# A change to a kernel

A Trainium2 kernel in raw Bass. Each change is traced through the code before it is run; then its result is given, and at the end why.

## The reference

~~~python
import numpy as np
import jax
import jax.numpy as jnp
def _softmax(x, axis=-1):
    return jax.nn.softmax(x, axis=axis)
def _gelu(x):
    return jax.nn.gelu(x, approximate=True)
def _silu(x):
    return jax.nn.silu(x)
def _sigmoid(x):
    return jax.nn.sigmoid(x)
def _layernorm(x, axis=-1, eps=1e-05):
    m = jnp.mean(x, axis=axis, keepdims=True)
    v = jnp.var(x, axis=axis, keepdims=True)
    return (x - m) / jnp.sqrt(v + eps)
def _scatter_add(tgt, idx, src, axis=0):
    return tgt.at[idx].add(src)
def _segment_sum(src, seg, n):
    return jax.ops.segment_sum(src, seg, n)
kernel_name = 'mk_seq_postln_d1_jaxref_r8_7b13cb'
def setup_inputs(seed: int=0):
    np.random.seed(seed)
    _w = jnp.asarray
    def _L0_attn_setup():
        import jax, jax.numpy as jnp
        import numpy as np
        B, S, HID = (1, 256, 512)
        NH, NKV = (32, 8)
        HD = HID // NH
        GROUPS = NH // NKV
        ROPE_THETA = 10000.0
        def _rope_cos_sin(seq_len, head_dim, dtype=jnp.float32):
            inv_freq = 1.0 / ROPE_THETA ** (jnp.arange(0, head_dim, 2, dtype=jnp.float32) / head_dim)
            t = jnp.arange(seq_len, dtype=jnp.float32)
            freqs = jnp.outer(t, inv_freq)
            emb = jnp.concatenate([freqs, freqs], axis=-1)
            return (jnp.cos(emb).astype(dtype), jnp.sin(emb).astype(dtype))
        def _rotate_half(x):
            x1, x2 = jnp.split(x, 2, axis=-1)
            return jnp.concatenate([-x2, x1], axis=-1)
        def _apply_rope(x, cos, sin):
            return x * cos[None, None] + _rotate_half(x) * sin[None, None]
        key = jax.random.key(seed)
        k1, k2, k3, k4, k5 = jax.random.split(key, 5)
        return {'hidden_states': jax.random.normal(k1, (B, S, HID), jnp.float32), 'Wq': jax.random.normal(k2, (NH * HD, HID), jnp.float32) * 0.02, 'Wk': jax.random.normal(k3, (NKV * HD, HID), jnp.float32) * 0.02, 'Wv': jax.random.normal(k4, (NKV * HD, HID), jnp.float32) * 0.02, 'Wo': jax.random.normal(k5, (HID, NH * HD), jnp.float32) * 0.02}
    _L0_attn_in = _L0_attn_setup()
    def _L0_ffn_setup():
        import jax, jax.numpy as jnp
        import numpy as np
        HID, INTER = (512, 1792)
        B, S = (2, 256)
        def _binary_diff_weight(w, base):
            d = w - base
            coeff = jnp.mean(jnp.abs(d))
            return base + coeff * jnp.sign(d)
        key = jax.random.key(seed)
        ks = jax.random.split(key, 7)
        return {'hidden_states': jax.random.normal(ks[0], (B, S, HID), dtype=jnp.float32), 'w1': jax.random.normal(ks[1], (INTER, HID), dtype=jnp.float32) * 0.02, 'mean_w1': jax.random.normal(ks[2], (INTER, HID), dtype=jnp.float32) * 0.02, 'w2': jax.random.normal(ks[3], (HID, INTER), dtype=jnp.float32) * 0.02, 'mean_w2': jax.random.normal(ks[4], (HID, INTER), dtype=jnp.float32) * 0.02, 'w3': jax.random.normal(ks[5], (INTER, HID), dtype=jnp.float32) * 0.02, 'mean_w3': jax.random.normal(ks[6], (INTER, HID), dtype=jnp.float32) * 0.02}
    _L0_ffn_in = _L0_ffn_setup()
    _d = {'L0_attn_hidden_states': _L0_attn_in['hidden_states'], 'L0_attn_Wq': _L0_attn_in['Wq'], 'L0_attn_Wk': _L0_attn_in['Wk'], 'L0_attn_Wv': _L0_attn_in['Wv'], 'L0_attn_Wo': _L0_attn_in['Wo'], 'L0_ffn_w1': _L0_ffn_in['w1'], 'L0_ffn_mean_w1': _L0_ffn_in['mean_w1'], 'L0_ffn_w2': _L0_ffn_in['w2'], 'L0_ffn_mean_w2': _L0_ffn_in['mean_w2'], 'L0_ffn_w3': _L0_ffn_in['w3'], 'L0_ffn_mean_w3': _L0_ffn_in['mean_w3']}
    _x0 = _d['L0_attn_hidden_states']
    _d['L0_attn_hidden_states'] = jax.random.normal(jax.random.fold_in(jax.random.key(seed), 1), (4, 512, 512), dtype=_x0.dtype)
    del _x0
    return _d
def reference(L0_attn_hidden_states, L0_attn_Wq, L0_attn_Wk, L0_attn_Wv, L0_attn_Wo, L0_ffn_w1, L0_ffn_mean_w1, L0_ffn_w2, L0_ffn_mean_w2, L0_ffn_w3, L0_ffn_mean_w3):
    def _L0_attn_ref(hidden_states, Wq, Wk, Wv, Wo):
        import jax, jax.numpy as jnp
        import numpy as np
        B, S, HID = (1, 256, 512)
        NH, NKV = (32, 8)
        HD = HID // NH
        GROUPS = NH // NKV
        ROPE_THETA = 10000.0
        def _rope_cos_sin(seq_len, head_dim, dtype=jnp.float32):
            inv_freq = 1.0 / ROPE_THETA ** (jnp.arange(0, head_dim, 2, dtype=jnp.float32) / head_dim)
            t = jnp.arange(seq_len, dtype=jnp.float32)
            freqs = jnp.outer(t, inv_freq)
            emb = jnp.concatenate([freqs, freqs], axis=-1)
            return (jnp.cos(emb).astype(dtype), jnp.sin(emb).astype(dtype))
        def _rotate_half(x):
            x1, x2 = jnp.split(x, 2, axis=-1)
            return jnp.concatenate([-x2, x1], axis=-1)
        def _apply_rope(x, cos, sin):
            return x * cos[None, None] + _rotate_half(x) * sin[None, None]
        bsz, q_len, _ = hidden_states.shape
        q = (hidden_states @ Wq.T).reshape(bsz, q_len, NH, HD).transpose(0, 2, 1, 3)
        k = (hidden_states @ Wk.T).reshape(bsz, q_len, NKV, HD).transpose(0, 2, 1, 3)
        v = (hidden_states @ Wv.T).reshape(bsz, q_len, NKV, HD).transpose(0, 2, 1, 3)
        cos, sin = _rope_cos_sin(q_len, HD, hidden_states.dtype)
        q = _apply_rope(q, cos, sin)
        k = _apply_rope(k, cos, sin)
        k = jnp.repeat(k, GROUPS, axis=1)
        v = jnp.repeat(v, GROUPS, axis=1)
        scale = 1.0 / jnp.sqrt(jnp.asarray(HD, hidden_states.dtype))
        logits = jnp.einsum('bhqd,bhkd->bhqk', q, k) * scale
        causal = jnp.tril(jnp.ones((q_len, q_len), dtype=bool))
        logits = jnp.where(causal[None, None], logits, jnp.finfo(logits.dtype).min)
        attn = jax.nn.softmax(logits, axis=-1)
        out = jnp.einsum('bhqk,bhkd->bhqd', attn, v)
        out = out.transpose(0, 2, 1, 3).reshape(bsz, q_len, NH * HD)
        return out @ Wo.T
    def _L0_ffn_ref(hidden_states, w1, mean_w1, w2, mean_w2, w3, mean_w3):
        import jax, jax.numpy as jnp
        import numpy as np
        HID, INTER = (512, 1792)
        B, S = (2, 256)
        def _binary_diff_weight(w, base):
            d = w - base
            coeff = jnp.mean(jnp.abs(d))
            return base + coeff * jnp.sign(d)
        W1 = _binary_diff_weight(w1, mean_w1)
        W2 = _binary_diff_weight(w2, mean_w2)
        W3 = _binary_diff_weight(w3, mean_w3)
        gate = jnp.einsum('bsh,ih->bsi', hidden_states, W1)
        up = jnp.einsum('bsh,ih->bsi', hidden_states, W3)
        h = jax.nn.silu(gate) * up
        return jnp.einsum('bsi,hi->bsh', h, W2)
    x = L0_attn_hidden_states
    x = _layernorm(x + _L0_attn_ref(x, L0_attn_Wq, L0_attn_Wk, L0_attn_Wv, L0_attn_Wo), axis=-1)
    x = _layernorm(x + _L0_ffn_ref(x, L0_ffn_w1, L0_ffn_mean_w1, L0_ffn_w2, L0_ffn_mean_w2, L0_ffn_w3, L0_ffn_mean_w3), axis=-1)
    return x
_drawn_inputs = setup_inputs
def setup_inputs(seed=0):
    import zlib
    import numpy as np
    out = dict(_drawn_inputs(seed))
    spreads = {}
    factors = {'L0_attn_Wq': 8.0, 'L0_attn_Wk': 8.0}
    for name, (base, spread) in spreads.items():
        noise = np.random.default_rng([zlib.crc32(name.encode()), seed]).standard_normal(out[name].shape)
        drawn = base * np.exp(spread * noise) if base else spread * noise
        out[name] = jnp.asarray(drawn.astype(out[name].dtype))
    for name, factor in factors.items():
        out[name] = (out[name] * factor).astype(out[name].dtype)
    return out
~~~

## The kernel

This version passes the check below. Parts that the changes do not touch are left out, as marked.

~~~python
from contextlib import ExitStack
import numpy as np
import concourse.bass as bass
from concourse import mybir
F32 = mybir.dt.float32
F32R = mybir.dt.float32r
BF16 = mybir.dt.bfloat16
ALU = mybir.AluOpType
ACT = mybir.ActivationFunctionType
AX_X = mybir.AxisListType.X
P = 128
B, S, D = 4, 512, 512
NH, NKV, HD = 32, 8, 16
GH = NH // NKV
F = 1792
KT = D // P
QT = S // P
NT = F // P
SCALE = float(HD) ** -0.5
EPS = 1e-5
MASKED = -3.0e38
ROWS = 6 * HD
Q_PARTS = (0, 0, 1, 1, 0, 2)
K_PARTS = (0, 1, 0, 1, 2, 0)
U1 = [(0, 0, 4), (1, 0, 2), (1, 2, 2)] + [(t, h, 1) for t in (2, 3) for h in range(GH)]
U2 = [(t, h, 1) for t in (0, 1) for h in range(GH)] + [(2, 0, 2), (2, 2, 2), (3, 0, 4)]
NU = len(U1)
LAST2 = [max(n for n, u in enumerate(U2) if u[0] == t) for t in range(QT)]
LAG = 2
NCO = NT
V_TILE, K_TILE = 5, 4
PROJECT = {0: (V_TILE, "cur"), 1: (2, "cur"), 2: (3, "cur"), 4: (0, "nxt"), 5: (K_TILE, "nxt"), 6: (1, "nxt")}
PROJECT_AT = (3, 5, 7, 8)
TURN = {1: 0, 3: 1}
ROPES = {1: 3, 2: 4, 4: 5, 5: 6, 6: 7}
SPLIT_X = {(2, 10): (0, 1), (3, 9): (2,), (3, 10): (3,)}
FIRST = ((K_TILE, 0), (0, 1), (1, 2))
N_ROPE = 5
OUT_STEP = 4
def uses(prev, cur, nxt):
    have, order = {"prev": prev, "cur": cur, "nxt": nxt}, []
    for st in range(NKV):
# ... lines 43 to 46 left out
        if st in PROJECT and have[PROJECT[st][1]]:
            order.append(("project", st))
        if st in TURN and cur:
# ... lines 50 to 53 left out
class Section:
    def __init__(self, b, prev, cur, nxt):
        self.b, self.prev, self.cur, self.nxt = b, prev, cur, nxt
        self.uses = uses(prev, cur, nxt)
        first, full = len(uses(False, True, True)), len(uses(True, True, True))
        if prev and cur and nxt:
            self.g0, self.parity = b * full + (len(FIRST) + first - full), (len(FIRST) + first) % 2
        else:
            self.g0 = len(FIRST) + (first + 2 * full if prev else 0) + (0 if cur else len(uses(True, True, False)))
            self.parity = self.g0 % 2
        assert full % 2 == 0
    def has(self, who):
        return {"prev": self.prev, "cur": self.cur, "nxt": self.nxt}[who]
    def use(self, what, st):
        n = self.uses.get((what, st))
        return None if n is None else (self.g0 + n, (self.parity + n) % 2)
    def behind(self, st, lag):
        g = st - lag
        if g >= 0:
            return (self.b * NKV + g, g) if self.cur else None
        return (self.b * NKV + g, g + NKV) if self.prev else None
    def tile(self, st, lag):
        g = self.behind(st, lag)
        if g is None or g[1] % 2 == 0:
            return None
        d = st - lag
        j = (d - 1) // 2
        return (self.b * KT + j, j % KT, self.b + j // KT)
def split_tile(sec, st):
    k = {0: 0, 1: 1, 3: 2, 4: 3}.get(st)
    return None if k is None or not sec.prev else ((sec.b - 1) * KT + k, k)
class Run:
    def __init__(self, eng, section):
        self.eng, self.section = eng, section
BANKS_P1, BANK_P2, BANK_O, BANK_G = (0, 1, 5), 2, 4, 6
def hold(eng, semaphore, value, passed):
    eng.wait_ge(semaphore, value)
    if not isinstance(value, int):
        eng.sem_inc(passed, 1)
def layer(nc, xt, x, wqkv, wo, wall, cos, sin, ident, identf, mask, out):
    with ExitStack() as top:
        def sem(name):
            return top.enter_context(nc.semaphore(name))
# ... lines 97 to 99 left out
        ready0 = sem("ready0")
# ... lines 101 to 104 left out
        g_done = sem("g_done")
# ... lines 106 to 115 left out
        p1_free = sem("p1_free")
        max_split = sem("max_split")
        max_part = sem("max_part")
        max_in = sem("max_in")
        p2_done = sem("p2_done")
        exped = sem("exped")
        pv_done = sem("pv_done")
        o_out = sem("o_out")
        o_kept = sem("o_kept")
        o_in = [sem(f"o_in{i}") for i in range(4)]
        den_in = sem("den_in")
        den_inv = sem("den_inv")
        inv_kept = sem("inv_kept")
# ... lines 129 to 140 left out
        coef_ps = sem("coef_ps")
# ... lines 142 to 162 left out
        PS = top.enter_context(nc.psum_tensor("PS", [P, 8, 512], F32))
        y = top.enter_context(nc.sbuf_tensor("y", [P, B * QT, D], F32))
        idf = top.enter_context(nc.sbuf_tensor("idf", [P, P], F32))
        asum = top.enter_context(nc.sbuf_tensor("asum", [P, 3, NCO], F32))
        few = top.enter_context(nc.sbuf_tensor("few", [P, 6, QT], F32))
        csum, coef, sd, mean, shift, rs = (few[:, n] for n in range(6))
        onesf = top.enter_context(nc.sbuf_tensor("onesf", [P, P], F32))
        bnst = top.enter_context(nc.sbuf_tensor("bnst", [P, QT, 6], F32))
        mv = top.enter_context(nc.sbuf_tensor("mv", [P, QT, 2], F32))
        BANK_Y = 4
        PAIRS = NT // 2
        UNITS = 2 * B
        def turn_bank(n):
            return n % 2 + (2 if n >= (B - 1) * KT else 0)
        o_dram = nc.dram_tensor("o_dram", (KT, 2 * GH, 2 * HD, S), F32, kind="Internal").ap()
        inv_dram = nc.dram_tensor("inv_dram", (KT, 2 * GH, S), F32, kind="Internal").ap()
        k_dram = nc.dram_tensor("k_dram", (3, HD, NKV, S), BF16, kind="Internal").ap()
        with ExitStack() as ctx:
            def sb(name, shape, dt):
                return ctx.enter_context(nc.sbuf_tensor(name, shape, dt))
            NC = NH * HD + 2 * NKV * HD
            NM = 3 * GH * QT
            woH, woL = sb("woH", [P, KT, D], F32R), sb("woL", [P, KT, D], F32R)
            idb, mk = sb("idb", [P, P], BF16), sb("mk", [P, P], BF16)
            Oe = sb("Oe", [P, S], F32)
            Oc = sb("Oc", [P, KT, S], F32)
            den, inv = sb("den", [P, 2 * GH * S // P], F32), sb("inv", [P, 2 * GH * S // P], F32)
            Inv = sb("Inv", [P, S], F32)
            OH, OL = sb("OH", [P, KT, S], F32R), sb("OL", [P, KT, S], F32R)
            negM = sb("negM", [P, 2, GH, QT], F32)
            mp_all = sb("mp", [P, P], BF16)
            mp = mp_all[:, 0:NM].rearrange("p (a h t) -> p a h t", a=3, h=GH)
            mT = sb("mT", [NM, P], BF16)
            with ExitStack() as first:
                def sb1(name, shape, dt):
                    return first.enter_context(nc.sbuf_tensor(name, shape, dt))
                wqH, wqL = sb1("wqH", [P, KT, NC], F32R), sb1("wqL", [P, KT, NC], F32R)
# ... lines 200 to 208 left out
                V = sb1("V", [P, QT, NKV, 2 * HD], F32)
            XH, XL = sb("XH", [P, KT, B, S], F32R), sb("XL", [P, KT, B, S], F32R)
# ... lines 211 to 221 left out
            raw_o = raw[:, Q0 + KT * NC:].rearrange("p (k n) -> p k n", k=KT)
            def g_bank(parity):
                return PS[:, BANK_G + parity, :]
            def sections(run):
                run.section(Section(0, False, True, True))
                for b in range(1, B - 1):
                    run.section(Section(b, True, True, True))
                run.section(Section(B - 1, True, True, False))
                run.section(Section(B, True, False, False))
            with nc.Block() as block:
                @block.sync
                def _(sp):
                    for k in range(KT):
                        if k < 2:
                            sp.dma_start(xraw[:, k], xt[0, :, k, :]).then_inc(xt_in[k], 16)
                        sp.dma_start(raw_q[:, k], wqkv[:, k]).then_inc(wq_in[k], 16)
                    for k in range(2, KT):
                        sp.wait_ge(xsplit, k - 1)
                        sp.dma_start(xraw[:, k % 2, :], xt[0, :, k, :]).then_inc(xt_in[k % 2], 16)
                    for dst, src in ((cs[:], cos), (sn[:], sin), (idb[:], ident), (mk[:], mask), (idf[:], identf),
                                     (raw_o, wo)):
                        sp.dma_start(dst, src).then_inc(raw_in, 16)
                    def load(i, par):
                        for t in range(3):
                            sp.dma_start(Wr[par][:, t], wall[t, i]).then_inc(w_in[par], 16)
                    def load_xt(b, k):
                        hold(sp, xsplit, b * KT + k - 1, passed)
                        sp.dma_start(xraw[:, k % 2, :], xt[b, :, k, :]).then_inc(xt_in[k % 2], 16)
                    def load_co(b, c):
                        hold(sp, co_abs, b * NCO + c + 1, passed)
                        sp.dma_start(co[:, c % 2], wall[b, c]).then_inc(co_in[c % 2], 16)
                    def stack_q(i, r, part, done):
                        hold(sp, done, r + 1, passed)
                        for n in range(6):
                            if Q_PARTS[n] == part:
                                sp.dma_start(Qs[HD * n:HD * (n + 1), 8 * i:8 * i + 8, :],
                                             parts[:, part, :]).then_inc(q_in[i], 16)
                    def keep_k(r, part, done):
                        hold(sp, done, r + 1, passed)
                        sp.dma_start(k_dram[part], parts[:, part, :]).then_inc(k_kept, 16)
                    def stack_k(b, half):
                        hold(sp, k_kept, b * 48, passed)
                        h = slice(4 * half, 4 * half + 4)
                        for n in range(6):
                            sp.dma_start(Ks[HD * n:HD * (n + 1), h, :], k_dram[K_PARTS[n], :, h, :]).then_inc(k_in[half], 16)
                    def stacks(tile, b, r, part):
                        done = (hi_out, mid_out, lo_out)[part]
                        if tile == K_TILE and isinstance(r, int) and r == 0:
                            sp.wait_ge(done, 1)
                            for n in range(6):
                                if K_PARTS[n] == part:
                                    sp.dma_start(Ks[HD * n:HD * (n + 1), :, :], parts[:, part, :]).then_inc(k_in[0], 16)
                        elif tile == K_TILE:
                            keep_k(r, part, done)
# ... lines 276 to 279 left out
                    def section(sec):
                        b = sec.b
                        for st in range(NKV):
                            if not sec.cur and st == 0:
                                sp.wait_ge(p2_done, (B * NKV - 2) * NU)
                                load(0, 0)
                            if sec.nxt and st < NCO // 2:
# ... lines 287 to 314 left out
                            t = sec.tile(st, 4)
# ... lines 316 to 325 left out
                            t = sec.tile(st, 3)
# ... lines 327 to 337 left out
                            t = sec.tile(st, 4)
# ... lines 339 to 362 left out
                def _(pool):
                    def weight_diff(it, par):
                        pool.wait_ge(w_in[par], (it + 1) * 48)
                        for t in range(3):
                            w = Wr[par][:, t]
                            pool.tensor_tensor(w[:, 0], w[:, 0], w[:, 1], ALU.subtract).then_inc(w_diff, 1)
                    def split_max(g):
                        m = negM[:, g[1] % 2]
                        hold(pool, max_in, g[0] * 16 + 16, passed)
                        hold(pool, p1_free, g[0] * NU + NU + 3, passed)
                        pool.tensor_copy(mp[:, 0], m).then_inc(max_part, 1)
                        pool.wait_ge(max_part, g[0] * 3 + 1)
                        pool.tensor_tensor(m, m, mp[:, 0], ALU.subtract).then_inc(max_part, 1)
                        hold(pool, max_part, g[0] * 3 + 2, passed)
                        pool.tensor_copy(mp[:, 1], m).then_inc(max_part, 1)
                        pool.wait_ge(max_part, g[0] * 3 + 3)
                        pool.tensor_tensor(mp[:, 2], m, mp[:, 1], ALU.subtract).then_inc(max_split, 1)
                    def rope_add(r, n):
                        pool.wait_ge(g_free, n + 3)
                        pool.tensor_tensor(rp[:, 0], rp[:, 0], rp[:, 1], ALU.add).then_inc(added, 1)
                    def remainder(r):
                        pool.wait_ge(hi_out, r + 1)
                        pool.tensor_tensor(rp[:, 1], rp[:, 0], parts[:, 0], ALU.subtract).then_inc(rest, 1)
                    def low(r):
                        pool.wait_ge(mid_out, r + 1)
                        pool.tensor_tensor(parts[:, 2], rp[:, 1], parts[:, 1], ALU.subtract).then_inc(lo_out, 1)
                    def split_x(b, k):
                        pool.wait_ge(xhigh, b * KT + k + 1)
                        pool.tensor_tensor(xL[:, k], xraw[:, k % 2], xH[:, k].bitcast(F32), ALU.subtract
                                           ).then_inc(xsplit, 1)
                    def diff(b, c):
                        pool.wait_ge(co_in[c % 2], (b * (NCO // 2) + c // 2 + 1) * 16)
                        pool.tensor_tensor(co[:, c % 2, 0], co[:, c % 2, 0], co[:, c % 2, 1],
                                           ALU.subtract).then_inc(co_diff, 1)
                    def section(sec):
                        b = sec.b
                        for st in range(NKV):
# ... lines 400 to 404 left out
                            if mine:
                                rope_add(r, sec.use("project", ps)[0])
                            if mine:
                                remainder(r)
                            if sec.nxt and st < NCO // 2:
                                diff(b, 2 * st)
                            t = sec.tile(st, 5)
                            if t:
                                pool.wait_ge(o_in[t[1]], t[2] * 16 + 16)
                                pool.wait_ge(inv_in, t[0] * 16 + 16)
                                o = Oc[:, t[1], :]
                                pool.tensor_tensor(o, o, Inv[:], ALU.mult).then_inc(o_norm, 1)
                            if mine:
# ... lines 418 to 422 left out
                                pool.wait_ge(o_high, t[0] + 1)
                                pool.tensor_tensor(OL[:, t[1]], Oc[:, t[1]], OH[:, t[1]].bitcast(F32), ALU.subtract
                                                   ).then_inc(o_split, 1)
                            if sec.nxt and st in (2, 3):
                                split_x(b + 1, 2 * st - 4)
                                split_x(b + 1, 2 * st - 3)
                            if not sec.cur and st in (0, 4):
                                weight_diff(0, st // 4)
                        if sec.prev:
                            pool.wait_ge(std_out, b)
                            pool.tensor_tensor(shift[:], mean[:], rs[:], ALU.mult).then_inc(shift_out, 1)
                    for k in range(KT):
                        split_x(0, k)
                    sections(Run(pool, section))
                    with pool.Fori(1, PAIRS) as it:
                        weight_diff(it, 0)
                        weight_diff(it, 1)
                    for b in range(B):
# ... lines 441 to 443 left out
                def _(act):
                    def sign(n3, par, t):
                        act.wait_ge(w_diff, n3 + t + 1)
                        act.activation(Wr[par][:, t, 0], Wr[par][:, t, 0], ACT.Sign).then_inc(w_sign, 1)
                    def sigmoid(n, par):
                        act.wait_ge(gu_done, n * 2 + 1)
                        act.wait_ge(h_out, n + 1)
                        act.activation(sg[:, par], PS[:, 2 * par, :], ACT.Sigmoid).then_inc(sig_out, 1)
                    def std(b):
                        act.wait_ge(var2_out, b + 1)
                        act.activation(rs[:], sd[:], ACT.Sqrt).then_inc(std2_out, 1)
                        act.wait_ge(shift2_out, b + 1)
                        for t in range(QT if b < B - 1 else 2):
                            yt = y[:, b * QT + t, :]
                            act.activation(yt, yt, ACT.Identity, bias=shift[:, t:t + 1], scale=rs[:, t:t + 1]
                                           ).then_inc(normed, 1)
                    def pair(it, first, last):
                        for u in range(UNITS):
                            i, b = u // B, u % B
# ... lines 463 to 472 left out
                    def turned_high(n):
                        act.wait_ge(t_done, n + 1)
                        act.activation(XH[:, n % KT, n // KT, :], PS[:, turn_bank(n), :], ACT.Copy).then_inc(t_high, 1)
                    def begin_ffn():
                        sigmoid(0, 0)
                        sigmoid(1, 1)
                    def high(r):
                        act.wait_ge(added, r + 1)
                        act.activation(parts[:, 0], rp[:, 0], ACT.Copy).then_inc(hi_out, 1)
                    def middle(r):
                        act.wait_ge(rest, r + 1)
                        act.activation(parts[:, 1], rp[:, 1], ACT.Copy).then_inc(mid_out, 1)
                    def exp_unit(g, n):
                        t, h, m = U2[n]
                        w = S - P * t
                        act.wait_ge(p2_done, g[0] * NU + n + 1)
                        if h == 0:
                            act.wait_ge(pv_done, g[0] * QT + t + 1)
                        act.activation(Pt[t][:, h:h + m, :],
                                       PS[:, BANK_P2 + (g[1] * NU + n) % 2, 0:m * w].rearrange("p (m w) -> p m w", m=m),
                                       ACT.Exp, scale=SCALE).then_inc(exped, 1)
                    def o_copy(g):
                        act.wait_ge(pv_done, g[0] * QT + 2 * QT)
                        act.wait_ge(o_kept, g[0] * 16 + 16)
                        act.activation(Oe[:], PS[:, BANK_O, :], ACT.Copy).then_inc(o_out, 1)
                    def abs_sum(b, c):
                        act.wait_ge(co_diff, b * NCO + c + 1)
                        act.activation(co[:, c % 2, 1], co[:, c % 2, 0], ACT.Abs,
                                       accum_out=asum[:, b, c:c + 1]).then_inc(co_abs, 1)
# ... lines 502 to 564 left out
                def _(dve):
                    flinks = [0, 0]
                    def flink(ins):
                        ins.then_inc(fchain, 1)
                        flinks[1] += 1
                        return flinks[0] + flinks[1]
                    def weights(n3, par, t):
                        dve.wait_ge(w_sign, n3 + t + 1)
                        w = Wr[par][:, t]
                        a = flink(dve.scalar_tensor_tensor(out=w[:, 0], in0=w[:, 0], scalar=coef[:, t:t + 1],
                                                          in1=w[:, 1], op0=ALU.mult, op1=ALU.add))
                        dve.wait_ge(fchain, a)
                        a = flink(dve.tensor_copy(WH[par][:, t], w[:, 0]))
                        dve.wait_ge(fchain, a)
                        dve.tensor_tensor(WL[par][:, t], w[:, 0], WH[par][:, t].bitcast(F32),
                                          ALU.subtract).then_inc(w_out, 1)
                    def silu(n, par):
                        dve.wait_ge(sig_out, n + 1)
                        a = flink(dve.tensor_tensor(hb[:], PS[:, 2 * par, :], sg[:, par], ALU.mult))
                        dve.wait_ge(fchain, a)
                        dve.wait_ge(gu_done, n * 2 + 2)
                        a = flink(dve.tensor_tensor(hf[:], PS[:, 2 * par + 1, :], hb[:], ALU.mult))
                        dve.wait_ge(fchain, a)
                        a = flink(dve.tensor_copy(hH[:, par], hf[:]))
                        dve.wait_ge(fchain, a)
                        dve.tensor_tensor(hL[:, par], hf[:], hH[:, par].bitcast(F32), ALU.subtract).then_inc(h_out, 1)
                    def accumulate(n, b):
                        for t in range(QT):
                            yt = y[:, b * QT + t, :]
                            dve.wait_ge(y_done, n * QT + t + 1)
                            dve.wait_ge(y_free, n * QT + t + 1)
                            dve.tensor_tensor(yt, PS[:, BANK_Y + t, :], yt, ALU.add).then_inc(y_free, 1)
# ... lines 597 to 635 left out
                    FCH_PAIR = 3 * UNITS + 2 * 6
                    FCH_START = 1 + 2 * 3 + 3 + FCH_PAIR
                    def turned_low(n):
                        dve.wait_ge(t_high, n + 1)
                        dve.tensor_tensor(XL[:, n % KT, n // KT, :], PS[:, turn_bank(n), :],
                                          XH[:, n % KT, n // KT, :].bitcast(F32), ALU.subtract).then_inc(t_out, 1)
                    def coefficients():
                        dve.wait_ge(co_abs, 3 * NCO + 2)
                        flink(dve.tensor_reduce(csum[:, 0:3], asum[:], AX_X, ALU.add))
                    def means():
                        dve.wait_ge(coef_ps, 1)
                        dve.tensor_scalar(coef[:, 0:3], PS[:, 0, 0:3], 1.0 / (F * D), None, ALU.mult).then_inc(coef_out, 1)
                        dve.wait_ge(coef_out, 1)
                    def begin_ffn():
                        weights(0, 0, 2)
                        silu(0, 0)
                        silu(1, 1)
                    links = [0, 0]
                    def link(ins):
                        ins.then_inc(chain, 1)
                        links[1] += 1
                        return links[0] + links[1]
                    def high_x(b, k):
                        dve.wait_ge(xt_in[k % 2], (b * 2 + k // 2 + 1) * 16)
                        dve.tensor_copy(xH[:, k, :], xraw[:, k % 2, :]).then_inc(xhigh, 1)
                    def rope_products(r, use, i):
                        ps, half = g_bank(use[1]), P // 2
                        if i == 0:
                            dve.wait_ge(g_done, use[0] + 1)
                            if not isinstance(r, int) or r:
                                dve.wait_ge(lo_out, r)
                            dve.tensor_tensor(rp[:, 0], ps, cs[:], ALU.mult)
                        elif i == 1:
                            dve.tensor_tensor(rp[0:half, 1], ps[half:P, :], sn[0:half, :], ALU.mult)
                        else:
                            dve.tensor_tensor(rp[half:P, 1], ps[0:half, :], sn[half:P, :], ALU.mult).then_inc(g_free, 1)
                    def maxima(g, n):
                        t, h, m = U1[n]
                        w = P * (t + 1)
                        dve.wait_ge(p1_done, g[0] * NU + n + 1)
                        dve.tensor_reduce(negM[:, g[1] % 2, h:h + m, t],
                                          PS[:, BANKS_P1[(g[1] * NU + n) % 3], 0:m * w].rearrange("p (m w) -> p m w", m=m),
                                          AX_X, ALU.max, negate=True).then_inc(p1_free, 1)
                    def max_copy(g, use):
                        dve.wait_ge(g_done, use[0] + 1)
                        dve.wait_ge(max_in, g[0] * 16 + 16)
                        dve.tensor_copy(mT[:], g_bank(use[1]).bitcast(BF16)[0:NM, 0:P]).then_inc(g_free, 1)
                    def turn_copy(half, use):
                        dve.wait_ge(g_done, use[0] + 1)
                        dve.tensor_copy(V[:, :, 4 * half:4 * half + 4, 0:HD],
                                        g_bank(use[1])[:, 0:2 * P].rearrange("p (t h d) -> p t h d", t=QT, d=HD)
                                        ).then_inc(g_free, 1)
                    def add_out(b, t, use):
                        yt = y[:, b * QT + t, :]
                        if t == 0:
                            dve.wait_ge(xn_in, B * 16)
                        dve.wait_ge(g_done, use[0] + 1)
                        dve.tensor_tensor(yt, g_bank(use[1]), yt, ALU.add).then_inc(g_free, 1)
                    def statistics(b, t, use):
                        yt = y[:, b * QT + t, :]
                        hold(dve, g_free, use[0] + 3, passed)
                        a = link(dve.bn_stats(bnst[:, t], yt))
                        hold(dve, chain, a, passed)
                        a = link(dve.bn_aggr(mv[:, t], bnst[:, t]))
                        if t == QT - 1:
                            dve.wait_ge(chain, a)
                            dve.tensor_scalar(mean[:], mv[:, :, 0], -1.0, None, ALU.mult)
                            a = link(dve.tensor_scalar(sd[:], mv[:, :, 1], EPS, None, ALU.add))
                            dve.wait_ge(chain, a)
                            dve.reciprocal(sd[:], sd[:]).then_inc(var_out, 1)
                    def first_tile(r, n):
                        for i in range(3):
                            rope_products(r, (n, n % 2), i)
                        dve.wait_ge(g_free, n + 3)
                        dve.tensor_tensor(rp[:, 0], rp[:, 0], rp[:, 1], ALU.add).then_inc(added, 1)
                        dve.wait_ge(hi_out, r + 1)
                        dve.tensor_tensor(rp[:, 1], rp[:, 0], parts[:, 0], ALU.subtract).then_inc(rest, 1)
                        dve.wait_ge(mid_out, r + 1)
                        dve.tensor_tensor(parts[:, 2], rp[:, 1], parts[:, 1], ALU.subtract).then_inc(lo_out, 1)
                    CH_SECTION = 2 * QT + 1
                    CH_FIRST = 2 * KT
                    def section(sec):
# ... lines 718 to 723 left out
                        for st in range(NKV):
                            g = (b * NKV + st, st) if sec.cur else None
                            t = sec.tile(st, 4)
                            for n in range(NU):
# ... lines 728 to 743 left out
                                if n == 4 and t:
                                    dve.wait_ge(den_in, t[0] * 16 + 16)
                                    dve.wait_ge(o_norm, t[0] + 1)
                                    dve.reciprocal(inv[:], den[:]).then_inc(den_inv, 1)
                                if not sec.cur and st < 2 and n in (2, 4, 6, 8):
                                    turned_low(4 * st + n // 2 - 1)
# ... lines 750 to 761 left out
                                if n == 9 and use and st not in ROPES:
                                    dve.wait_ge(g_done, use[0] + 1)
                                    dve.tensor_copy(vT[:], g_bank(use[1])).then_inc(g_free, 1)
                            if not sec.cur and st == 0:
                                coefficients()
# ... lines 767 to 778 left out
                                    yt = y[:, (b - 1) * QT + t, :]
                                    dve.tensor_scalar(yt, yt, mv[:, t, 0:1], rs[:, t:t + 1], ALU.subtract,
                                                      ALU.mult).then_inc(x1_out, 1)
                        assert not full or links[1] == CH_SECTION
                    dve.memset(V[:], 1.0).then_inc(ready0, 1)
                    dve.memset(Ks[:], 1.0).then_inc(ready0, 1)
                    dve.memset(mp_all[:], 0.0).then_inc(ready0, 1)
                    dve.memset(onesf[:], 1.0).then_inc(ready0, 1)
                    for ring in (g_free, exped, co_abs, h_out):
                        dve.sem_inc(ring, 2)
                    for ring, free in ((p1_free, 3), (pv_done, QT), (o_out, 1), (o_norm, 1), (o_kept, 16), (max_in, 16), (o_split, 4),
                                       (y_free, 16)):
                        dve.sem_inc(ring, free)
# ... lines 792 to 807 left out
                def _(pe):
                    def three(dst, stH, stL, moH, moL, k, n):
                        pe.matmul(dst, stH, moH, start=(k == 0), stop=False)
                        pe.matmul(dst, stH, moL, start=False, stop=False)
                        return pe.matmul(dst, stL, moH, start=False, stop=(k == n - 1))
                    def gate_up(n, n3, par, wpar, b):
                        pe.wait_ge(h_out, n + 1)
                        for t in range(2):
                            pe.wait_ge(w_out, n3 + t + 1)
                            for k in range(KT):
                                c = slice(P * k, P * (k + 1))
                                m = three(PS[:, 2 * par + t, :], WH[wpar][:, t, c], WL[wpar][:, t, c],
                                          XH[:, k, b, :], XL[:, k, b, :], k, KT)
                            m.then_inc(gu_done, 1)
                    def down(n, n3, par, wpar):
                        pe.wait_ge(h_out, n + 3)
                        pe.wait_ge(w_out, n3 + 3)
                        for t in range(QT):
                            pe.wait_ge(y_free, n * QT + t + 13)
                            c = slice(P * t, P * (t + 1))
                            three(PS[:, BANK_Y + t, :], hH[:, par, c], hL[:, par, c], WH[wpar][:, 2], WL[wpar][:, 2],
                                  0, 1).then_inc(y_done, 1)
                    def pair(it, first, last):
                        for u in range(UNITS):
                            i, n, v = u // B, it * UNITS + u, u + 1
                            if first and u == 0:
                                pass
                            elif v < UNITS:
                                if first and v == B - 1:
                                    turn_last()
                                gate_up(n + 1, it * 6 + 3 * (v // B), v % 2, v // B, v % B)
                            elif not last:
                                gate_up(n + 1, it * 6 + 6, 0, 0, 0)
                            down(n, it * 6 + 3 * i, u % 2, i)
                    def turn_x1(n):
                        k, b = n % KT, n // KT
                        for t in range(QT):
                            m = pe.transpose(PS[:, turn_bank(n), P * t:P * (t + 1)], y[:, b * QT + t, P * k:P * (k + 1)],
                                             idf[:])
                        m.then_inc(t_done, 1)
                    def turn_early(n):
                        if n >= 2:
                            pe.wait_ge(t_out, n - 1)
                        turn_x1(n)
                    def turn_last():
                        pe.wait_ge(h_out, 4)
                        pe.wait_ge(x1_out, B * QT)
                        for n in range((B - 1) * KT, B * KT):
                            pe.wait_ge(t_out, n - 1)
                            turn_x1(n)
                        pe.wait_ge(t_out, B * KT)
                    def begin_ffn():
                        pe.wait_ge(t_out, (B - 1) * KT)
                        gate_up(0, 0, 0, 0, 0)
                        pe.wait_ge(exped, B * NKV * NU + 2)
                        gate_up(1, 0, 1, 0, 1)
                    def project(b, tile, use, k):
                        if k == 0:
                            pe.wait_ge(g_free, use[0] + 1)
                        pe.wait_ge(xsplit, b * KT + k + 1)
                        c = slice(P * tile, P * (tile + 1))
                        m = three(g_bank(use[1]), wqH[:, k, c], wqL[:, k, c], xH[:, k], xL[:, k], k, KT)
                        if k == KT - 1:
                            m.then_inc(g_done, 1)
                    def turn(half, use, v_use):
                        hold(pe, g_free, use[0] + 1, passed)
                        hold(pe, g_free, v_use + 3, passed)
                        rows = slice(64 * half, 64 * half + 64)
                        for t in range(QT):
                            m = pe.transpose(g_bank(use[1])[:, 64 * t:64 * (t + 1)], vT[rows, P * t:P * (t + 1)],
                                             idf[rows, rows])
                        m.then_inc(g_done, 1)
                    def pass1(g, n):
                        t, h0, m = U1[n]
                        w = P * (t + 1)
                        bank = PS[:, BANKS_P1[(g[1] * NU + n) % 3], :]
                        pe.wait_ge(p1_free, g[0] * NU + n + (3 if g[1] + n == 0 else 1))
                        for i in range(m):
                            pe.matmul(bank[:, i * w:(i + 1) * w], Qs[0:ROWS, GH * g[1] + h0 + i, P * t:P * (t + 1)],
                                      Ks[0:ROWS, g[1], 0:w], start=True, stop=False)
                            last = pe.matmul(bank[:, (i + 1) * w - P:(i + 1) * w], idb[:], mk[:], start=False, stop=True)
                        last.then_inc(p1_done, 1)
                    def max_transpose(g, use):
                        pe.wait_ge(max_split, g[0] + 1)
                        pe.wait_ge(g_free, use[0] + 1)
                        pe.transpose(g_bank(use[1]).bitcast(BF16)[:, 0:P], mp_all[:], idb[:]).then_inc(g_done, 1)
                    def pass2(g, n):
                        t, h0, m = U2[n]
                        w = S - P * t
                        bank = PS[:, BANK_P2 + (g[1] * NU + n) % 2, :]
                        pe.wait_ge(exped, g[0] * NU + n + 1)
                        if n == 0:
                            pe.wait_ge(max_in, g[0] * 16 + 32)
                        for i in range(m):
                            pe.matmul(bank[:, i * w:(i + 1) * w], Ks[0:ROWS + 3, g[1], P * t:P * (t + 1)],
                                      Qs[0:ROWS + 3, GH * g[1] + h0 + i, P * t:S], start=True, stop=False)
                            last = pe.matmul(bank[:, i * w:i * w + P], mk[:], idb[:], start=False, stop=True)
                        last.then_inc(p2_done, 1)
                    def pv(g, t0):
                        if t0 == 0:
                            pe.wait_ge(o_out, g[0] + 1)
                        pe.wait_ge(exped, g[0] * NU + LAST2[t0 + 1] + 3)
                        for t in (t0, t0 + 1):
                            for h in range(GH):
                                last = pe.matmul(PS[32 * h:32 * (h + 1), BANK_O, P * t:S], V[:, t, g[1], :],
                                                 Pt[t][:, h, :], start=(t == 0), stop=(t == QT - 1),
                                                 tile_position=(0, 32 * h))
                            last.then_inc(pv_done, 1)
                    def project_out(b, t, use, k):
                        if k == 0:
                            pe.wait_ge(g_free, use[0] + 1)
                            if t == 0:
                                pe.wait_ge(wsplit, 2 * KT)
                        pe.wait_ge(o_split, b * KT + k + 5)
                        c = slice(P * t, P * (t + 1))
                        m = three(g_bank(use[1]), OH[:, k, c], OL[:, k, c], woH[:, k], woL[:, k], k, KT)
                        if k == KT - 1:
                            m.then_inc(g_done, 1)
                    def section(sec):
                        b = sec.b
                        for st in range(NKV):
# ... lines 929 to 937 left out
                            up, out_use = sec.use("project", st), sec.use("out", st)
                            for n in range(NU):
                                if g1:
                                    pass1(g1, n)
                                if g2:
                                    pass2(g2, n)
                                if n == 2 and g3:
                                    pv(g3, 2)
                                if n in PROJECT_AT and up:
                                    tile, who = PROJECT[st]
                                    project(b + (who == "nxt"), tile, up, PROJECT_AT.index(n))
                                if not sec.cur and st < 2 and n in (2, 4, 6, 8):
                                    m = 4 * st + n // 2 - 1
                                    if m == 0:
                                        pe.wait_ge(p1_free, B * NKV * NU + 3)
                                        pe.wait_ge(x1_out, (B - 1) * QT)
                                    turn_early(m)
# ... lines 955 to 962 left out
                                        project_out(b - 1, st - OUT_STEP, out_use, k)
                                if n == 3 and sec.use("max", st):
                                    max_transpose(sec.behind(st, 1), sec.use("max", st))
                            if not sec.cur and st == 1:
                                pe.wait_ge(fchain, 1)
                                pe.wait_ge(t_out, 2 * KT)
                                pe.matmul(PS[:, 0, 0:3], onesf[:], csum[:, 0:3], start=True, stop=True).then_inc(coef_ps, 1)
                            if not sec.cur and st == 2:
                                pe.wait_ge(coef_out, 1)
                                for n in range(2 * KT, 3 * KT):
                                    turn_early(n)
                            if not sec.cur and st == 3:
                                begin_ffn()
                    pe.wait_ge(ready0, 4)
                    for k in range(KT):
                        pe.wait_ge(wsplit, k + 1)
# ... lines 979 to 999 left out
    def up(w):
        return w.reshape(NT, P, KT, P).transpose(0, 3, 2, 1).reshape(NT, P, D)
    def down(w):
        return w.T.reshape(NT, P, D)
# ... lines 1004 to 1006 left out
def constants():
    inv = (1.0 / 10000.0 ** (np.arange(0, HD, 2, dtype=np.float32) / HD)).astype(np.float32)
    ang = np.outer(np.arange(S, dtype=np.float32), inv).astype(np.float32)
    rows = np.repeat(ang.T, 8, axis=0)
    cos = np.concatenate([np.cos(rows), np.cos(rows)], axis=0)
    sin = np.concatenate([-np.sin(rows), np.sin(rows)], axis=0)
    return {"cos": cos.astype(np.float32), "sin": sin.astype(np.float32),
            "ident": np.eye(P, dtype=np.float32).astype(mybir.dt.np(BF16)), "identf": np.eye(P, dtype=np.float32),
            "mask": np.where(np.tri(P, dtype=bool), np.float32(0), np.float32(MASKED)).astype(mybir.dt.np(BF16))}
_ORDER = ("xt", "x", "wqkv", "wo", "wall", "cos", "sin", "ident", "identf", "mask")
def kernel(**inputs):
    from concourse import bacc
    from concourse.bass_utils import run_bass_kernel_spmd
    arrays = {**lay_out({k: np.asarray(v) for k, v in inputs.items()}), **constants()}
    arrays = {k: np.ascontiguousarray(arrays[k]) for k in _ORDER}
    nc = bacc.Bacc("TRN2", target_bir_lowering=False, num_devices=1)
    args = [nc.dram_tensor(k, a.shape, mybir.dt.from_np(a.dtype), kind="ExternalInput").ap() for k, a in arrays.items()]
    out = nc.dram_tensor("out", (B, P, QT, D), F32, kind="ExternalOutput").ap()
    layer(nc, *args, out)
    r = run_bass_kernel_spmd(nc, [arrays], core_ids=[0])
    return r.results[0]["out"].transpose(0, 2, 1, 3).reshape(B, S, D)
~~~

## The check

Each version is built for the chip and then run in the instruction-level simulator with its race detector on. The run must end, and the outputs must be finite and agree with the reference within bounds. A version can fail by a data race, a semaphore race, a deadlock, NaN or inf, wrong values, a read of memory that it has not written, or a refusal by the build. The simulator fills memory that was never written with NaN and refuses most reads of bytes that still belong to an earlier tile. The race detector takes semaphore waits and drains, with what follows from them, as order. Queue order serves between TensorE's matmuls and transposes, except in the row-tile case below; on another engine it does not order a compute instruction's write after an earlier compute instruction's read, whatever the distance. It also counts as data races, when nothing orders them, two engines on one PSUM bank and 32-partition quadrant, reads included; two matmuls from different row tiles of one tiling mode into one bank and quadrant; and two Pool instructions in which different Q7 cores both read or both write the same 16 partitions, the cores being counted from each operand's start partition. A wait on an engine's compute instruction covers its earlier compute instructions. Most reads of SBUF or PSUM bytes last written under another tensor's name are refused, padding included.

## Change 1, to the kernel above

~~~diff
--- before.py
+++ after.py
@@ -27,6 +27,7 @@
 NU = len(U1)
 LAST2 = [max(n for n, u in enumerate(U2) if u[0] == t) for t in range(QT)]
 LAG = 2
+CUT = (0, 2)
 NCO = NT
 V_TILE, K_TILE = 5, 4
 PROJECT = {0: (V_TILE, "cur"), 1: (2, "cur"), 2: (3, "cur"), 4: (0, "nxt"), 5: (K_TILE, "nxt"), 6: (1, "nxt")}
@@ -119,6 +120,7 @@
         max_in = sem("max_in")
         p2_done = sem("p2_done")
         exped = sem("exped")
+        cut = sem("cut")
         pv_done = sem("pv_done")
         o_out = sem("o_out")
         o_kept = sem("o_kept")
@@ -166,7 +168,7 @@
         asum = top.enter_context(nc.sbuf_tensor("asum", [P, 3, NCO], F32))
         few = top.enter_context(nc.sbuf_tensor("few", [P, 6, QT], F32))
         csum, coef, sd, mean, shift, rs = (few[:, n] for n in range(6))
-        onesf = top.enter_context(nc.sbuf_tensor("onesf", [P, P], F32))
+        onesf = top.enter_context(nc.sbuf_tensor("onesf", [P, 1], F32))
         bnst = top.enter_context(nc.sbuf_tensor("bnst", [P, QT, 6], F32))
         mv = top.enter_context(nc.sbuf_tensor("mv", [P, QT, 2], F32))
         BANK_Y = 4
@@ -377,6 +379,10 @@
                         pool.tensor_copy(mp[:, 1], m).then_inc(max_part, 1)
                         pool.wait_ge(max_part, g[0] * 3 + 3)
                         pool.tensor_tensor(mp[:, 2], m, mp[:, 1], ALU.subtract).then_inc(max_split, 1)
+                    def cut_future(g, t):
+                        pool.wait_ge(exped, g[0] * NU + LAST2[t] + 3)
+                        p = Pt[t][:, :, 0:P]
+                        pool.affine_select(p, p, [[0, GH], [1, P]], ALU.is_ge, zero, 0, -1).then_inc(cut, 1)
                     def rope_add(r, n):
                         pool.wait_ge(g_free, n + 3)
                         pool.tensor_tensor(rp[:, 0], rp[:, 0], rp[:, 1], ALU.add).then_inc(added, 1)
@@ -408,6 +414,8 @@
                                 remainder(r)
                             if sec.nxt and st < NCO // 2:
                                 diff(b, 2 * st)
+                            if sec.behind(st, LAG):
+                                cut_future(sec.behind(st, LAG), CUT[0])
                             t = sec.tile(st, 5)
                             if t:
                                 pool.wait_ge(o_in[t[1]], t[2] * 16 + 16)
@@ -426,11 +434,14 @@
                             if sec.nxt and st in (2, 3):
                                 split_x(b + 1, 2 * st - 4)
                                 split_x(b + 1, 2 * st - 3)
+                            if sec.behind(st, LAG):
+                                cut_future(sec.behind(st, LAG), CUT[1])
                             if not sec.cur and st in (0, 4):
                                 weight_diff(0, st // 4)
                         if sec.prev:
                             pool.wait_ge(std_out, b)
                             pool.tensor_tensor(shift[:], mean[:], rs[:], ALU.mult).then_inc(shift_out, 1)
+                    zero = pool.to_reg(0.0)
                     for k in range(KT):
                         split_x(0, k)
                     sections(Run(pool, section))
@@ -899,14 +910,16 @@
                         if n == 0:
                             pe.wait_ge(max_in, g[0] * 16 + 32)
                         for i in range(m):
-                            pe.matmul(bank[:, i * w:(i + 1) * w], Ks[0:ROWS + 3, g[1], P * t:P * (t + 1)],
-                                      Qs[0:ROWS + 3, GH * g[1] + h0 + i, P * t:S], start=True, stop=False)
-                            last = pe.matmul(bank[:, i * w:i * w + P], mk[:], idb[:], start=False, stop=True)
+                            last = pe.matmul(bank[:, i * w:(i + 1) * w], Ks[0:ROWS + 3, g[1], P * t:P * (t + 1)],
+                                             Qs[0:ROWS + 3, GH * g[1] + h0 + i, P * t:S], start=True, stop=t in CUT)
+                            if t not in CUT:
+                                last = pe.matmul(bank[:, i * w:i * w + P], mk[:], idb[:], start=False, stop=True)
                         last.then_inc(p2_done, 1)
                     def pv(g, t0):
                         if t0 == 0:
                             pe.wait_ge(o_out, g[0] + 1)
                         pe.wait_ge(exped, g[0] * NU + LAST2[t0 + 1] + 3)
+                        pe.wait_ge(cut, g[0] * len(CUT) + sum(c <= t0 + 1 for c in CUT))
                         for t in (t0, t0 + 1):
                             for h in range(GH):
                                 last = pe.matmul(PS[32 * h:32 * (h + 1), BANK_O, P * t:S], V[:, t, g[1], :],
@@ -941,7 +954,7 @@
                                     pass1(g1, n)
                                 if g2:
                                     pass2(g2, n)
-                                if n == 2 and g3:
+                                if n == 3 and g3:
                                     pv(g3, 2)
                                 if n in PROJECT_AT and up:
                                     tile, who = PROJECT[st]
@@ -966,7 +979,7 @@
                             if not sec.cur and st == 1:
                                 pe.wait_ge(fchain, 1)
                                 pe.wait_ge(t_out, 2 * KT)
-                                pe.matmul(PS[:, 0, 0:3], onesf[:], csum[:, 0:3], start=True, stop=True).then_inc(coef_ps, 1)
+                                pe.matmul(PS[:, 0, 0:3], onesf[:].broadcast_to([P, P]), csum[:, 0:3], start=True, stop=True).then_inc(coef_ps, 1)
                             if not sec.cur and st == 2:
                                 pe.wait_ge(coef_out, 1)
                                 for n in range(2 * KT, 3 * KT):
~~~

### Trace

1. The hunks in order.
- `CUT = (0, 2)`: the diagonal blocks whose mask moves from PE to Pool.
- `cut`: one new semaphore.
- `onesf`: shrinks from [128, 128] to [128, 1] fp32.
- `cut_future`: a Pool `affine_select` in place on `Pt[t][:, :, 0:128]`; waits on `exped`, increments `cut`.
- Pool section: two calls for `behind(st, 2)`, one after `diff(b, 2 * st)`, one after the `split_x` pair; `zero` is made before `sections`.
- `pass2`: no mask matmul for t = 0 and 2; `stop=t in CUT`. Banks 2 and 3.
- `pv`: an extra wait on `cut`.
- PE section: `pv(g3, 2)` moves from n == 2 to n == 3.
- Coefficient matmul: `onesf[:].broadcast_to([P, P])` as stationary operand.

2. Does the select keep the same triangle? `mk[i, j]` is 0 for j <= i, else -3e38. As stationary operand against the identity it gives `mk.T`: partition p (key), column j (query), masked where p > j. The select computes 0 + j - p with `[[0, GH],[1, P]]`, base 0, multiplier -1, and keeps it where `is_ge` 0. The kept set is p <= j, for each of 4 heads. The fill of 0.0 equals exp of the masked logit. Same triangle. Columns past 128 of the block are later queries and need no mask.

3. PSUM groups. For t = 0, m = 1, w = 512: one matmul with start and stop fills bank 2 or 3. For t = 2, m = 2, w = 256: two starts in one bank on columns 0:256 and 256:512. The second start clears the bits, not the data, and nothing accumulates afterwards. For t = 1, w = 384: start, then mask with `stop=True`, as before. For t = 3 too, each head's pair runs consecutively. `last` is bound in every path, so `p2_done` still rises once per unit.

4. Counts on `exped`. U2 has t = 0 at n 0-3, t = 1 at 4-7, t = 2 at 8 and 9, t = 3 at 10; `LAST2` = [3, 7, 9, 10], NU = 11. The ring starts at 2. After unit n of group g it is 11g + n + 3. `cut_future(g, 0)` waits for 11g + 6, all four heads of t = 0. `cut_future(g, 2)` waits for 11g + 12, units 8 and 9. For g = 0: 6 and 12; g = 15: 171 and 177; g = 31: 347 and 353. All increments after the initial ones come from ACT's exps in order.

5. Counts on `cut`. Pool makes 2 per group: 2g + 1 after t = 0, 2g + 2 after t = 2. `pv(g, 0)` waits 2g + 1 (only c = 0 is <= 1), `pv(g, 2)` waits 2g + 2. Last group 31: 63 and 64. One incrementing engine with its calls in the same order, so no other increment can satisfy the wait.

6. Is the rewrite of Pt[t] by the next group ordered after Pool? `exp_unit` at h == 0 waits `pv_done >= 4g + t + 1`; starting from 4, that means pv of block t in group g - 1. That pv waited for `cut`. So select, pv, next exp form a chain for t = 0 and t = 2. A single Pool instruction reads and writes p element by element over 128 partitions from partition 0; each Q7 core owns its own 16, and the next Pool instructions touch other tensors.

7. Can Pool's new waits close a cycle? In step st, Pool does `rope_add`, `remainder`, `diff`, then waits for exp unit 3 of the group whose pass2 runs in this same step. `middle` needs `rest`, produced before that wait. `low` comes after it, but the printed PE waits up to n = 3 name no `lo_out`. The ACT order around `o_high`, which needs `o_norm` issued after the new wait, is left out; if it stood before exp unit 3 it would block, and nothing printed shows that.

8. The second call. At st = 2 Pool passes `split_x(b+1, 0)` and `(b+1, 1)`, tied by `SPLIT_X` to DVE n = 10, then waits for exp unit 9. PE meets the matching `pv(g3, 2)` only in step 3 at n = 3. Step 2's pass1 and pass2 finish without it. At st = 3 the splits wait for DVE n = 9 and 10, and the next demand is st = 4, n = 3. Hence the dependence always points to an earlier step.

9. Moving `pv` to n == 3. Before it PE runs `pass2(g2, 3)`, which needs `exped >= 11g + 4`, exp unit 1. ACT's `o_copy` of the older group would block only if placed before exp unit 1; its place is left out. For V: `turn` for half 1 happens in step 3, while head 7 of the older batch is read in step 2; the DVE copy waits on a later PE instruction, and MATMULs complete in program order.

10. Operands. `affine_select` works on SBUF, which GpSimd can reach. `zero` is assigned in the Pool block before any call of `cut_future`, so the closure finds it. `onesf[:]` is still filled by DVE's memset with `ready0`; the broadcast repeats column 0 along the free dimension, dim 0 still steps one partition. The stationary operand reads 1.0 in all 128 columns, so the sums are equal. `onesf` shrinks by 508 bytes per partition. The semaphore names printed are below the 256 on the core, of which some are reserved.

11. Is removing the mask before Exp numerically safe? The bias rows carry the causal maximum only, so a future logit can lie above it. Wq and Wk have std 0.16; q and k elements have std about 3.6, scaled logits about 13. For query 0 the maximum is a single logit; 127 unmasked others may exceed it by typically 35, and e^35 is finite. fp32 overflow needs 88.7. With a large query norm and a low own logit this is rare per head, but there are 128 batch-head pairs, so an inf in Pt[0] is possible in perhaps a fifth or more of draws. In block 2 the maximum covers at least 257 keys, so the risk is slight.

12. Would such an inf spread? The select replaces it by the fill rather than multiplying, and both pv matmuls of the pair wait for `cut`, so numerator and denominator read 0. Only a stop on an intermediate inf would expose it.

13. Weighing. No certain fault appears. The riskiest new access is Pool's in-place write of Pt, closed toward PE by `pe.wait_ge(cut, ...)` and toward ACT by `pv_done`. Residual risks are an intermediate overflow in block 0 and the unprinted ACT order. The forecast is a pass.

Verdict before the run: it passes the check (chance of passing: 70 in 100).

### Result

The version produced NaN or inf.

~~~text
NonfiniteError: dt.float32@PS_set+1024:[[4096, 128], [1, 512]]_acted has 110 nonfinite elements, 0.1678466796875%
~~~

## Trying a fix

Step 11 found it: offset 1024 with 512 columns is bank 2 holding block 0, and 110 values of 65536 are nonfinite after `ACT.Exp`. Block 0 must be masked before the exponential; blocks 2 and 3, whose maxima cover at least 257 keys, can be cut afterwards.

~~~diff
--- before.py
+++ after.py
@@ -28,5 +28,5 @@
 LAST2 = [max(n for n, u in enumerate(U2) if u[0] == t) for t in range(QT)]
 LAG = 2
-CUT = (0, 2)
+CUT = (2, 3)
 NCO = NT
 V_TILE, K_TILE = 5, 4
@@ -415,6 +415,4 @@
                             if sec.nxt and st < NCO // 2:
                                 diff(b, 2 * st)
-                            if sec.behind(st, LAG):
-                                cut_future(sec.behind(st, LAG), CUT[0])
                             t = sec.tile(st, 5)
                             if t:
@@ -436,4 +434,5 @@
                                 split_x(b + 1, 2 * st - 3)
                             if sec.behind(st, LAG):
+                                cut_future(sec.behind(st, LAG), CUT[0])
                                 cut_future(sec.behind(st, LAG), CUT[1])
                             if not sec.cur and st in (0, 4):
@@ -920,5 +919,6 @@
                             pe.wait_ge(o_out, g[0] + 1)
                         pe.wait_ge(exped, g[0] * NU + LAST2[t0 + 1] + 3)
-                        pe.wait_ge(cut, g[0] * len(CUT) + sum(c <= t0 + 1 for c in CUT))
+                        if t0:
+                            pe.wait_ge(cut, g[0] * len(CUT) + len(CUT))
                         for t in (t0, t0 + 1):
                             for h in range(GH):
~~~

Block 0 regains its mask matmul, so its future logits exponentiate to 0. Two blocks still go to Pool, and `pv(g, 2)` waits for 2g + 2, both cuts of its group. An overflow in blocks 2 or 3 would need a future logit 88 above a maximum of 257 keys, which is very unlikely. The new risk is Pool's wait for exp unit 10 at the step's end, with the ACT order left out. A pass is likely. Chance of passing: 80 in 100.

The patched version passed the check.

The message names bank 2 and 512 columns, and a pair of block 2 (2 x 256 columns) also fills 512 columns of a bank, so the message alone does not single out block 0. The pass does: block 2 stays unmasked before Exp and no value is nonfinite, so block 0 was the block that overflowed, and blocks 2 and 3 stay finite on these inputs; the patched version was not run on a chip. The patch cures the fault here: block 0 is masked before Exp again, and Pool cuts block 3 in its place. It gives up the move of block 0's mask off PE. Blocks 2 and 3 rest on a numeric margin, not on a bound. No other printed place needs mending.

## Why change 1 failed

The value that Exp subtracts must cover every key that Exp sees, or the excess must be bounded. Here the maximum comes from `pass1`, which is masked, so it covers causal keys only. Before the change, the mask matmul in `pass2` made the same cut, and that protected Exp. `cut_future` waits on `exped`, so its zero always comes too late for a check that stops on a nonfinite intermediate.

On a chip, a select that fills would replace the inf before `pv`. This is not run.

The trace in hindsight. Step 11 reached the cause, and its reading of block 2 as a slight risk agrees with the patched version, which leaves blocks 2 and 3 unmasked before Exp and passes. It put the chance of an inf in block 0 at perhaps a fifth or more, without working out the tail over all queries and heads.

Step 12 rightly says that only a stop on an intermediate inf would expose the fault, but nothing after it asks how likely that stop is. The check names NaN or inf as a failure of its own, beside wrong values, so such a stop had to be counted as a likely end of the run.

Step 13 is where the forecast went wrong. It kept the overflow only as a residual risk and ranked the in-place write of `Pt` as the riskiest access. The order there is closed, while the unbounded operand of Exp in block 0 was the real risk.

To carry over. When a causal mask moves from before Exp to after it, check whether the subtracted maximum still covers every key that Exp sees. If it covers only the causal keys, bound the excess against 88.7 in fp32 block by block, since this check also stops on an intermediate inf.
